# A change to a kernel

A Trainium2 kernel in raw Bass. Each change is traced through the code before it is run; then its result is given, and at the end why.

## The inputs

From the reference program:

~~~python
kernel_name = 'mk_seq_preln_d1_jaxref_r8_f4f777'
_drawn_inputs = setup_inputs
def setup_inputs(seed: int=0):
    np.random.seed(seed)
    _w = jnp.asarray
    def _L0_attn_setup():
        import jax, jax.numpy as jnp
        import numpy as np
        import math
        D = 128
        H = 16
        HEAD_D = D // H
        T = 256
        B = 4
        key = jax.random.key(seed)
        k1, k2, k3 = jax.random.split(key, 3)
        x = jax.random.normal(k1, (B, T, D), dtype=jnp.float32)
        w_attn = jax.random.normal(k2, (D, D + 2 * HEAD_D), dtype=jnp.float32) * (1.0 / math.sqrt(D))
        w_proj = jax.random.normal(k3, (D, D), dtype=jnp.float32) * (1.0 / math.sqrt(D))
        return {'x': x, 'w_attn': w_attn, 'w_proj': w_proj}
    _L0_attn_in = _L0_attn_setup()
    def _L0_ffn_setup():
        import jax, jax.numpy as jnp
        import numpy as np
        DIM = 128
        HEADS = 8
        NUM_EXPERTS = 8192
        NUM_KEYS = 32
        DIM_KEY = 64
        TOPK = 16
        def _rmsnorm(v, g):
            scale = jnp.sqrt(jnp.asarray(v.shape[-1], v.dtype))
            n = jnp.maximum(jnp.linalg.norm(v, axis=-1, keepdims=True), 1e-12)
            return v / n * g * scale
        key = jax.random.key(seed)
        ks = jax.random.split(key, 6)
        B, N = (2, 64)
        x = jax.random.normal(ks[0], (B, N, DIM), dtype=jnp.float32)
        gamma = jnp.ones((DIM,), dtype=jnp.float32)
        wq = jax.random.normal(ks[1], (2 * HEADS * DIM_KEY, DIM), dtype=jnp.float32) * 0.02
        keys = jax.random.normal(ks[2], (HEADS, NUM_KEYS, 2, DIM_KEY), dtype=jnp.float32) * 0.02
        table_down = jax.random.normal(ks[3], (NUM_EXPERTS, DIM), dtype=jnp.float32) * 0.02
        table_up = jax.random.normal(ks[4], (NUM_EXPERTS, DIM), dtype=jnp.float32) * 0.02
        return {'x': x, 'gamma': gamma, 'wq': wq, 'keys': keys, 'table_down': table_down, 'table_up': table_up}
    _L0_ffn_in = _L0_ffn_setup()
    _d = {'L0_attn_x': _L0_attn_in['x'], 'L0_attn_w_attn': _L0_attn_in['w_attn'], 'L0_attn_w_proj': _L0_attn_in['w_proj'], 'L0_ffn_gamma': _L0_ffn_in['gamma'], 'L0_ffn_wq': _L0_ffn_in['wq'], 'L0_ffn_keys': _L0_ffn_in['keys'], 'L0_ffn_table_down': _L0_ffn_in['table_down'], 'L0_ffn_table_up': _L0_ffn_in['table_up']}
    _x0 = _d['L0_attn_x']
    _d['L0_attn_x'] = jax.random.normal(jax.random.fold_in(jax.random.key(seed), 1), (16, 256, 128), dtype=_x0.dtype)
    del _x0
    return _d
def setup_inputs(seed=0):
    import zlib
    import numpy as np
    out = dict(_drawn_inputs(seed))
    spreads = {'L0_ffn_gamma': (1.0, 0.6)}
    factors = {'L0_ffn_wq': 8.0, 'L0_ffn_keys': 8.0, 'L0_ffn_table_down': 8.0, 'L0_ffn_table_up': 8.0}
    for name, (base, spread) in spreads.items():
        noise = np.random.default_rng([zlib.crc32(name.encode()), seed]).standard_normal(out[name].shape)
        drawn = base * np.exp(spread * noise) if base else spread * noise
        out[name] = jnp.asarray(drawn.astype(out[name].dtype))
    for name, factor in factors.items():
        out[name] = (out[name] * factor).astype(out[name].dtype)
    return out
~~~

## The kernel

This version passes the check below. Parts that the changes do not touch are left out, as marked.

~~~python
import concourse.bass as bass
from concourse import mybir
from contextlib import ExitStack
FP32 = mybir.dt.float32
BF16 = mybir.dt.bfloat16
FP16 = mybir.dt.float16
ALU = mybir.AluOpType
ACT = mybir.ActivationFunctionType
AX = mybir.AxisListType
P = 128
BATCHES, T, D = 16, 256, 128
TILES = T // P
H, HD = 16, 8
FH, KEYS, DK = 8, 32, 64
EXPERTS = KEYS * KEYS
CH = EXPERTS // P
TOPK = 16
LISTS = 2 * FH
LN_EPS = 1e-5
MASKED = -float(2 ** 100)
LOWEST = -3.0e38
SIM_PEAK = float(2 ** 15)
Q_PIECE = (0, 0, 0, 1, 1, 2)
K_PIECE = (0, 1, 2, 0, 1, 0)
STACK = len(Q_PIECE) * HD
PAIR_BLOCKS = ((0, 1, 16), (1, 1, 8), (2, 2, 5), (4, 4, 3), (8, 8, 1))
PAIRS = sum(na * nb for _, na, nb in PAIR_BLOCKS)
BANK = 512
MAX_STEPS = 12
def later(batch):
    return not isinstance(batch, int) or batch > 0
def held(eng, value):
    return value if isinstance(value, int) else eng.to_reg(value)
def build(nc, x, w_attn, w_proj, gamma, wq, keys, down, up, consts, out):
    ctx = ExitStack()
    with ctx:
        def sb(name, shape, dt=FP32):
            return ctx.enter_context(nc.sbuf_tensor(name, shape, dt))
        raised = {}
        def signal(name, per_batch=1):
            sem = ctx.enter_context(nc.semaphore(name))
            raised[sem] = per_batch
            return sem
        def at(sem, batch, n):
            return batch * raised[sem] + n
        def every(sem, batch):
            return at(sem, batch, raised[sem])
        y_scratch = nc.dram_tensor("y_scratch", (2 * HD, H, T), FP32, kind="Internal").ap()
        q_scratch = nc.dram_tensor("q_scratch", (P, 3, T), BF16, kind="Internal").ap()
        SEL = P + 2 * BANK + T
        ident = sb("ident", [P, P])
        cb = sb("cb", [P, SEL], BF16)
        ident_bf = cb[:, 0:P]
        mask_q = cb[:, P:P + BANK].rearrange("p (n k) -> p n k", k=P)
# ... lines 55 to 71 left out
        xhat_t = sb("xhat_t", [P, T])
        qk_piece = sb("qk_piece", [P, 3, 2 * T], BF16)
        qk_rest = sb("qk_rest", [P, 2 * T])
        v_next = sb("v_next", [P, TILES, HD])
        q_stack = sb("q_stack", [STACK + 1, H, T], BF16)
        k_stack = sb("k_stack", [STACK + 1, T], BF16)
        v_cols = sb("v_cols", [P, TILES, 32])
        late_scores = sb("late_scores", [P, H, T], BF16)
        halves = [sb("halves", [P, H, TILES, P], BF16)]
        row = late_scores[:, :, :].rearrange("p h t -> p (h t)")
        for w in (64, 32, 16, 8):
            halves.append(row[:, 0:H * TILES * w].rearrange("p (h j k) -> p h j k", h=H, j=TILES))
            row = row[:, H * TILES * w:]
        neg_max = sb("neg_max", [P, H, TILES])
        max_t = sb("max_t", [H * TILES, P], BF16)
        probs0 = sb("probs0", [P, H, T])
        probs1 = sb("probs1", [P, H, P])
        weighed = sb("weighed", [P, 2, BANK])
        y_in = sb("y_in", [P, 2, T])
        y_t = sb("y_t", [P, T])
        xres = sb("xres", [P, TILES, D])
        x2 = sb("x2", [P, TILES, D])
        x2_kept = sb("x2_kept", [P, TILES, D])
        stat2 = sb("stat2", [P, TILES, 6])
        mv2 = sb("mv2", [P, TILES, 2])
# ... lines 97 to 129 left out
        score = [ctx.enter_context(nc.psum_tensor(f"score{n}", [P, EXPERTS], FP32)) for n in range(2)]
        att = [ctx.enter_context(nc.psum_tensor(f"att{n}", [P, BANK], FP32)) for n in range(2)]
        misc = [ctx.enter_context(nc.psum_tensor(f"misc{n}", [P, BANK], FP32)) for n in range(2)]
        weights_in = signal("weights_in")
        consts_in = signal("consts_in")
        ones_in = signal("ones_in")
        setup_pool = signal("setup_pool", 4)
        setup_dve = signal("setup_dve")
        wkey_made = signal("wkey_made")
        wkey_read = signal("wkey_read")
        setup_done = signal("setup_done", 2)
        x_in = signal("x_in", 16)
        ln1_step = signal("ln1_step", 5)
# ... lines 143 to 147 left out
        v_made = signal("v_made")
        qk_high = signal("qk_high")
        qk_rest_made = signal("qk_rest_made")
        qk_middle = signal("qk_middle")
        qk_low = signal("qk_low")
        v_next_made = signal("v_next_made")
# ... lines 154 to 158 left out
        max_tp = signal("max_tp")
        max_t_made = signal("max_t_made")
        max_row_in = signal("max_row_in", 16)
        att_scores = signal("att_scores", MAX_STEPS)
        att_probs = signal("att_probs", MAX_STEPS)
        v_copied = signal("v_copied")
        av_made = signal("av_made")
        av_kept = signal("av_kept", 2)
        av_stored = signal("av_stored", 4 * 16)
        y_loaded = signal("y_loaded", 2 * 16)
        y_inverse = signal("y_inverse")
        y_t_made = signal("y_t_made")
        proj_made = signal("proj_made")
        xres_in = signal("xres_in", 16)
        x2_made = signal("x2_made")
        ln2_step = signal("ln2_step", 6)
# ... lines 175 to 188 left out
        SELECT = 3 * LISTS + len(PAIR_BLOCKS) + 1 + 3 * FH + 1
# ... lines 190 to 207 left out
        block = ctx.enter_context(nc.Block())
        def schedule(eng, prologue, iteration):
            prologue()
            iteration(0, d=False, f=True, a=True, p=True)
            with eng.Fori(1, BATCHES - 2) as i:
                iteration(i, d=True, f=True, a=True, p=True)
            iteration(BATCHES - 2, d=True, f=True, a=True, p=False)
            iteration(BATCHES - 1, d=True, f=True, a=False, p=False)
            iteration(BATCHES, d=True, f=False, a=False, p=False)
        @block.sync
        def _(eng):
# ... lines 219 to 226 left out
            def load_residual(b):
                value = held(eng, at(x2_made, b, 0))
                if later(b):
                    eng.wait_ge(setup_dve, 1)
                    eng.wait_ge(x2_made, value)
                eng.dma_start(xres[:, :, :], x_v[b]).then_inc(xres_in, 16)
            def stack_pieces(b):
                value = held(eng, every(qk_high, b))
                read = held(eng, at(stack_in, b, 0))
                used = held(eng, at(att_scores, b, 0))
                stored = held(eng, every(scratch_in, b))
                eng.wait_ge(qk_high, value)
                eng.wait_ge(qk_middle, value)
                eng.wait_ge(qk_low, value)
                if later(b):
                    eng.wait_ge(stack_in, read)
                eng.dma_start(q_scratch, qk_piece[:, :, 0:T]).then_inc(scratch_in, 16)
                if later(b):
                    eng.wait_ge(att_scores, used)
                eng.wait_ge(scratch_in, stored)
                view = q_scratch.rearrange("(h d) s t -> s d h t", d=HD)
                for c in range(len(Q_PIECE)):
                    rows = slice(c * HD, (c + 1) * HD)
                    eng.dma_start(q_stack[rows, :, :], view[Q_PIECE[c]]).then_inc(stack_in, 16)
                    eng.dma_start(k_stack[rows, :],
                                  qk_piece[D - 2 * HD:D - HD, K_PIECE[c], T:2 * T]).then_inc(stack_in, 16)
            def place_max_row(b):
                value = held(eng, every(max_t_made, b))
                used = held(eng, at(att_scores, b, 0))
                eng.wait_ge(max_t_made, value)
                if later(b):
                    eng.wait_ge(att_scores, used)
                row = q_stack[STACK:STACK + 1, :, :].rearrange("o h (j t) -> o (h j) t", t=P)
                eng.dma_start(row, max_t[:, :]).then_inc(max_row_in, 16)
            def spread_weighed(b):
                value = held(eng, every(av_kept, b))
                read = held(eng, at(y_loaded, b, 0))
                used = held(eng, at(y_t_made, b, 0))
                stored = held(eng, every(av_stored, b))
                eng.wait_ge(av_kept, value)
                if later(b):
                    eng.wait_ge(y_loaded, read)
                for g in range(4):
                    src = weighed[32 * g:32 * g + 2 * HD, :, :].rearrange("e n (h t) -> e (n h) t", t=T)
                    eng.dma_start(y_scratch[:, 4 * g:4 * g + 4, :], src).then_inc(av_stored, 16)
                if later(b):
                    eng.wait_ge(y_t_made, used)
                eng.wait_ge(av_stored, stored)
                for n in range(2):
                    src = y_scratch[n * HD:(n + 1) * HD, :, :].rearrange("d h t -> h d t")
                    eng.dma_start(y_in[:, n, :], src).then_inc(y_loaded, 16)
            def store(b):
                value = held(eng, every(fin_made, b))
                eng.wait_ge(setup_dve, 1)
                eng.wait_ge(fin_made, value)
                eng.dma_start(out_v[b], fin[:, :, :]).then_inc(out_stored, 16)
            def prologue():
                load_x(0)
                eng.dma_start(consts_f, consts).then_inc(consts_in, 16)
                eng.dma_start(ident[:, :], consts[:, 0:P]).then_inc(consts_in, 16)
                for dst, src in ((wa[:, :], w_attn), (wp[:, :], w_proj), (gam[:, :], gamma),
                                 (wqs[:, :], wq.rearrange("k l d -> k (l d)")), (keyt[:, :], keys), (wdt[:, :], down),
                                 (wu[:, :, :], up.rearrange("(c p) d -> p c d", p=P))):
                    eng.dma_start(dst, src).then_inc(weights_in, 16)
                eng.wait_ge(setup_dve, 3)
                eng.dma_start(k_stack[STACK:STACK + 1, :], ones_row).then_inc(ones_in, 16)
                load_x(1)
                stack_pieces(0)
                load_residual(0)
                place_max_row(0)
                spread_weighed(0)
                stack_pieces(1)
            def iteration(i, d, f, a, p):
                if p:
                    load_x(i + 2)
                if a:
                    load_residual(i + 1)
                    place_max_row(i + 1)
                    spread_weighed(i + 1)
                if d:
                    store(i - 1)
                if p:
                    stack_pieces(i + 2)
            schedule(eng, prologue, iteration)
            eng.wait_ge(out_stored, every(out_stored, BATCHES - 1))
        @block.gpsimd
        def _(eng):
            def rstd(b):
                eng.wait_ge(ln1_step, every(ln1_step, b))
                if later(b):
                    eng.wait_ge(xhat_made, at(xhat_made, b, 0))
                eng.tensor_tensor(rstd1[:, :], ln_tmp[:, :], half_neg[:, :], ALU.pow).then_inc(rstd1_made, 1)
            def qk_low_piece(b):
                eng.wait_ge(qk_middle, every(qk_middle, b))
                if later(b):
                    eng.wait_ge(stack_in, at(stack_in, b, 0))
                    eng.wait_ge(scratch_in, at(scratch_in, b, 0))
                eng.tensor_tensor(qk_piece[:, 2, :], qk_rest[:, :], qk_piece[:, 1, :],
                                  ALU.subtract).then_inc(qk_low, 1)
# ... lines 326 to 343 left out
                else:
                    eng.wait_ge(acc_added, at(acc_added, b, j * (FH - 1) + h - 1))
                    so_far = acc[:, j, :]
                eng.tensor_tensor(acc[:, j, :], so_far, prob[:, j * FH + h, :], ALU.add).then_inc(acc_added, 1)
            def prologue():
                eng.memset(half_neg[:, :], -0.5).then_inc(setup_pool, 1)
                eng.memset(v_cols[:, :, :], 0.0).then_inc(setup_pool, 1)
                eng.memset(all_ones[:, :], 1.0).then_inc(setup_pool, 1)
                eng.wait_ge(setup_pool, 3)
                eng.memset(v_cols[:, :, HD:2 * HD], 1.0).then_inc(setup_pool, 1)
                rstd(0)
                rstd(1)
                qk_low_piece(0)
                eng.wait_ge(unit_step, 3)
                eng.tensor_tensor(unit_inv[:, :], unit[:, :], half_neg[:, 0:1], ALU.pow).then_inc(unit_step, 1)
                qk_low_piece(1)
                scale(0)
                sim_low_piece(0, 0)
                sim_low_piece(0, 1)
# ... lines 363 to 387 left out
        def _(eng):
            def xhat_back(b):
                eng.wait_ge(xhat_tp, every(xhat_tp, b))
                if later(b):
                    eng.wait_ge(v_made, at(v_made, b, 0))
                eng.activation(xhat_t[:, :], misc[0][:, 0:T], ACT.Copy).then_inc(xhat_t_made, 1)
            def qk_high_piece(b):
                eng.wait_ge(qk_made, every(qk_made, b))
                if later(b):
                    eng.wait_ge(stack_in, at(stack_in, b, 0))
                    eng.wait_ge(scratch_in, at(scratch_in, b, 0))
                eng.activation(qk_piece[:, 0, :], misc[1][:, :], ACT.Copy).then_inc(qk_high, 1)
            def qk_middle_piece(b):
                eng.wait_ge(qk_rest_made, every(qk_rest_made, b))
                eng.activation(qk_piece[:, 1, :], qk_rest[:, :], ACT.Copy).then_inc(qk_middle, 1)
            def v_back(b):
                eng.wait_ge(v_made, every(v_made, b))
                if later(b):
                    eng.wait_ge(v_copied, at(v_copied, b, 0))
                eng.activation(v_next[:, :, :], misc[0][:, 0:TILES * HD].rearrange("p (j e) -> p j e", e=HD),
                               ACT.Copy).then_inc(v_next_made, 1)
            def copy_v(b):
                if later(b):
                    eng.wait_ge(av_made, at(av_made, b, 0))
                else:
                    eng.wait_ge(setup_pool, 4)
                eng.wait_ge(v_next_made, every(v_next_made, b))
                eng.activation(v_cols[:, :, 0:HD], v_next[:, :, :], ACT.Copy).then_inc(v_copied, 1)
            def max_scores_back(b, u):
                eng.wait_ge(max_scores, at(max_scores, b, u + 1))
                if u == 0 and later(b):
                    eng.wait_ge(max_step, at(max_step, b, 0))
                if u < 4:
                    dst = halves[0][:, 4 * u:4 * u + 4, 0, :]
                    src = att[u % 2][:, :].rearrange("p (h k) -> p h k", h=4)
                else:
                    dst = late_scores[:, 2 * (u - 4):2 * (u - 3), :].rearrange("p h k -> p (h k)")
                    src = att[u % 2][:, :]
                eng.activation(dst, src, ACT.Copy).then_inc(max_kept, 1)
            def max_back(b):
                eng.wait_ge(max_tp, every(max_tp, b))
                if later(b):
                    eng.wait_ge(max_row_in, at(max_row_in, b, 0))
                eng.activation(max_t[:, :], misc[0][0:H * TILES, 0:P], ACT.Copy).then_inc(max_t_made, 1)
            def att_exp(b, u):
                if u == 0 and later(b):
                    eng.wait_ge(av_made, at(av_made, b, 0))
                eng.wait_ge(att_scores, at(att_scores, b, u + 1))
                if u < 8:
                    dst = probs0[:, 2 * u:2 * u + 2, :].rearrange("p h t -> p (h t)")
                else:
                    dst = probs1[:, 4 * (u - 8):4 * (u - 7), :].rearrange("p h t -> p (h t)")
                eng.activation(dst, att[u % 2][:, :], ACT.Exp, scale=float(HD) ** -0.5).then_inc(att_probs, 1)
            def weighed_back(b):
                eng.wait_ge(av_made, every(av_made, b))
                if later(b):
                    eng.wait_ge(av_stored, at(av_stored, b, 0))
                for n in range(2):
                    eng.activation(weighed[:, n, :], att[n][:, :], ACT.Copy).then_inc(av_kept, 1)
            def copy_x2(b):
                eng.wait_ge(x2_made, every(x2_made, b))
                if later(b):
                    eng.wait_ge(fin_made, at(fin_made, b, 0))
                eng.activation(x2_kept[:, :, :], x2[:, :, :], ACT.Copy).then_inc(x2_copied, 1)
            def xn_back(b):
                eng.wait_ge(xn_tp, every(xn_tp, b))
                if later(b):
                    eng.wait_ge(hidden, at(hidden, b, 0))
                    eng.wait_ge(sim_made, at(sim_made, b, 0))
                eng.activation(xn_t[:, :], misc[0][:, 0:T], ACT.Copy).then_inc(xn_t_made, 1)
            def sim_back(b, j):
                eng.wait_ge(sim_made, at(sim_made, b, j + 1))
                if later(b):
                    eng.wait_ge(select_step, at(select_step, b, 0))
                    eng.wait_ge(sim_low, at(sim_low, b, 0))
                eng.activation(sim[:, j, :], misc[1 - j][:, :], ACT.Copy).then_inc(sim_kept, 1)
            def sim_high_piece(b, j):
                eng.wait_ge(sim_kept, at(sim_kept, b, j + 1))
                if later(b):
                    eng.wait_ge(piece_tp, at(piece_tp, b, 0))
                v = sim[:, j, :].rearrange("p (h k) -> p h k", h=FH)
                eng.activation(pieces[:, j, :, 0, :], v, ACT.Copy).then_inc(sim_high, 1)
            def pieces_back(b, j):
                eng.wait_ge(piece_tp, at(piece_tp, b, j + 1))
                if later(b):
                    eng.wait_ge(scores_made, at(scores_made, b, 0))
                eng.activation(pieces_t[:, j, :, :].rearrange("p h t -> p (h t)"),
                               misc[j][:, :].bitcast(FP16), ACT.Copy).then_inc(piece_t_made, 1)
            def activate(b, n):
                eng.wait_ge(hidden, at(hidden, b, n + 1))
# ... lines 478 to 494 left out
            def pair_probs(b, j, h):
                g = j * FH + h
                eng.wait_ge(scores_made, at(scores_made, b, g + 1))
                if later(b):
                    eng.wait_ge(acc_added, at(acc_added, b - 1, j * (FH - 1) + max(h, 1)))
                elif g == 0:
                    eng.wait_ge(setup_dve, 3)
                    eng.wait_ge(norms_made, 1)
                eng.activation(prob[:, g, :], score[g % 2][:, :], ACT.Exp, bias=neg_lse[:, j, h:h + 1],
                               scale=unit[:, :]).then_inc(prob_made, 1)
            def prologue():
                xhat_back(0)
                qk_high_piece(0)
                v_back(0)
                copy_v(0)
                qk_middle_piece(0)
                xhat_back(1)
                for u in range(MAX_STEPS):
                    max_scores_back(0, u)
                max_back(0)
                for u in range(MAX_STEPS):
                    att_exp(0, u)
                weighed_back(0)
                qk_high_piece(1)
                v_back(1)
                qk_middle_piece(1)
                xn_back(0)
                sim_back(0, 0)
                sim_back(0, 1)
                sim_high_piece(0, 0)
                sim_high_piece(0, 1)
            def iteration(i, d, f, a, p):
# ... lines 527 to 564 left out
                if a:
                    att_exp(i + 1, 10)
                    att_exp(i + 1, 11)
                if f:
                    pair_probs(i, 0, 2)
                    pair_probs(i, 0, 3)
                if a:
                    weighed_back(i + 1)
                if p:
                    qk_middle_piece(i + 2)
                if f:
                    for h in range(4, FH):
                        pair_probs(i, 0, h)
                    log_sum(i, 1)
# ... lines 579 to 598 left out
        def _(eng):
# ... lines 600 to 621 left out
            def qk_remainder(b):
                eng.wait_ge(qk_high, every(qk_high, b))
                eng.wait_ge(qk_made, every(qk_made, b))
                if later(b):
                    eng.wait_ge(qk_low, at(qk_low, b, 0))
                eng.tensor_tensor(qk_rest[:, :], misc[1][:, :], qk_piece[:, 0, :],
                                  ALU.subtract).then_inc(qk_rest_made, 1)
            def fold_max(b, first, last):
                if first == 0:
# ... lines 631 to 643 left out
                    eng.wait_ge(max_tp, at(max_tp, b, 0))
                eng.tensor_reduce(neg_max[:, :, :], halves[4][:, :, :, :], AX.X, ALU.max,
                                  negate=True).then_inc(max_step, 1)
            def make_y(b):
                if later(b):
                    eng.wait_ge(proj_made, at(proj_made, b, 0))
                eng.wait_ge(y_loaded, every(y_loaded, b))
                eng.reciprocal(y_t[:, :], y_in[:, 1, :]).then_inc(y_inverse, 1)
                eng.wait_ge(y_inverse, every(y_inverse, b))
                eng.tensor_tensor(y_t[:, :], y_in[:, 0, :], y_t[:, :], ALU.mult).then_inc(y_t_made, 1)
            def make_x2(b):
                eng.wait_ge(proj_made, every(proj_made, b))
                eng.wait_ge(xres_in, every(xres_in, b))
                if later(b):
                    eng.wait_ge(x2_copied, at(x2_copied, b, 0))
                if later(b):
                    eng.wait_ge(xn_made, at(xn_made, b, 0))
                eng.tensor_tensor(x2[:, :, :].rearrange("p j d -> p (j d)"),
                                  xres[:, :, :].rearrange("p j d -> p (j d)"),
                                  att[1][:, 0:TILES * D], ALU.add).then_inc(x2_made, 1)
                eng.wait_ge(x2_made, every(x2_made, b))
                if later(b):
                    eng.wait_ge(scale2_made, at(scale2_made, b, 0))
                for j in range(TILES):
                    eng.bn_stats(stat2[:, j, :], x2[:, j, :]).then_inc(ln2_step, 1)
                value = held(eng, at(ln2_step, b, TILES))
                eng.wait_ge(setup_dve, 1)
                eng.wait_ge(ln2_step, value)
                for j in range(TILES):
                    eng.bn_aggr(mv2[:, j, :], stat2[:, j, :]).then_inc(ln2_step, 1)
                eng.wait_ge(ln2_step, at(ln2_step, b, 2 * TILES))
                eng.tensor_scalar(bounded[:, :], mv2[:, :, 1], LN_EPS, 1e-24 / D, ALU.add,
                                  ALU.mult).then_inc(ln2_step, 1)
                eng.wait_ge(ln2_step, at(ln2_step, b, 2 * TILES + 1))
                eng.tensor_tensor(bounded[:, :], mv2[:, :, 1], bounded[:, :], ALU.max).then_inc(ln2_step, 1)
            def make_xn(b):
                eng.wait_ge(scale2_made, every(scale2_made, b))
                eng.wait_ge(ln2_step, every(ln2_step, b))
                if later(b):
                    eng.wait_ge(xn_tp, at(xn_tp, b, 0))
                for j in range(TILES):
                    eng.tensor_scalar(xn[:, j, :], x2[:, j, :], mv2[:, j, 0:1], scale2[:, j:j + 1],
                                      ALU.subtract, ALU.mult).then_inc(xn_made, 1)
# ... lines 687 to 749 left out
            def sum_best(b, j):
                eng.wait_ge(exps_made, at(exps_made, b, j + 1))
                eng.tensor_reduce(total[:, j, :], exps[:, j, :, :], AX.X, ALU.add).then_inc(total_made, 1)
            def log_sum_exp(b, j):
                if later(b):
                    eng.wait_ge(prob_made, at(prob_made, b, 0))
                eng.wait_ge(log_made, at(log_made, b, j + 1))
                eng.scalar_tensor_tensor(neg_lse[:, j, :], best[:, j, :, 0], neg_unit[:, :],
                                         log_total[:, j, :], ALU.mult, ALU.subtract).then_inc(lse_step, 1)
                eng.wait_ge(select_step, at(select_step, b, (j + 1) * SELECT))
                eng.wait_ge(lse_step, at(lse_step, b, j + 1))
                eng.scalar_tensor_tensor(cut_arg[:, j, :], cut[:, j, :], unit[:, :],
                                         neg_lse[:, j, :], ALU.mult, ALU.add).then_inc(cut_arg_made, 1)
            def mask(b, j, h):
                g = j * FH + h
                if h == 0:
                    eng.wait_ge(cut_prob_made, at(cut_prob_made, b, j + 1))
                eng.wait_ge(prob_made, at(prob_made, b, g + 1))
                eng.scalar_tensor_tensor(prob[:, g, :], prob[:, g, :], cut_prob[:, j, h:h + 1], prob[:, g, :],
                                         ALU.is_ge, ALU.mult).then_inc(prob_masked, 1)
# ... lines 770 to 816 left out
            def iteration(i, d, f, a, p):
                if f:
                    select_keys(i, 0)
                    select_pairs(i, 0)
                if a:
                    fold_max(i + 1, 0, 1)
                if f:
                    sum_best(i, 0)
                if a:
                    fold_max(i + 1, 1, 6)
                if d:
                    gate(i - 1, 0)
                    gate(i - 1, 1)
                if p:
                    ln1(i + 2)
                if f:
                    log_sum_exp(i, 0)
                if p:
                    make_xhat(i + 2)
                if f:
                    select_keys(i, 1)
                if d:
                    finish(i - 1)
                if f:
                    select_pairs(i, 1)
                    mask(i, 0, 0)
                    mask(i, 0, 1)
                if p:
                    qk_remainder(i + 2)
                if f:
                    sum_best(i, 1)
                    for h in range(2, 7):
                        mask(i, 0, h)
                if a:
                    make_y(i + 1)
                if f:
                    mask(i, 0, 7)
                    log_sum_exp(i, 1)
                if a:
                    make_x2(i + 1)
                if f:
                    mask(i, 1, 0)
                if a:
                    make_xn(i + 1)
                if f:
                    for h in range(1, FH):
                        mask(i, 1, h)
            schedule(eng, prologue, iteration)
        @block.tensor
        def _(eng):
            def fold_keys():
                eng.wait_ge(weights_in, 7 * 16)
                for l in range(LISTS):
                    ins = eng.matmul(misc[1][:, l * KEYS:(l + 1) * KEYS], wqs[:, l * D:(l + 1) * D],
                                     keyt[:, l * KEYS:(l + 1) * KEYS], start=True, stop=True)
                ins.then_inc(wkey_made, 1)
            def two_transposes(bank, src, sig):
                for j in range(TILES):
                    ins = eng.transpose(bank[:, j * P:(j + 1) * P], src[:, j, :], ident[:, :])
                ins.then_inc(sig, 1)
            def xhat_transpose(b, reader, of_batch):
                eng.wait_ge(xhat_made, every(xhat_made, b))
                eng.wait_ge(reader, every(reader, of_batch))
                two_transposes(misc[0], xhat, xhat_tp)
            def project_qkv(b, reader, of_batch):
                eng.wait_ge(xhat_t_made, every(xhat_t_made, b))
                eng.wait_ge(reader, every(reader, of_batch))
                eng.matmul(misc[1][:, 0:T], wa[:, 0:D], xhat_t[:, :], start=True, stop=True)
                eng.matmul(misc[1][:, T:2 * T], wa[:, 2 * HD:D + 2 * HD], xhat_t[:, :],
                           start=True, stop=True).then_inc(qk_made, 1)
                for j in range(TILES):
                    ins = eng.matmul(misc[0][:, j * HD:(j + 1) * HD], xhat_t[:, j * P:(j + 1) * P],
                                     wa[:, D + HD:D + 2 * HD], start=True, stop=True)
                ins.then_inc(v_made, 1)
            def scores_for_max(b, u):
                if u == 0:
                    if later(b):
                        eng.wait_ge(av_kept, at(av_kept, b, 0))
                    eng.wait_ge(stack_in, every(stack_in, b))
                elif u == 1:
                    if later(b):
                        eng.wait_ge(x2_made, at(x2_made, b, 0))
                else:
                    eng.wait_ge(max_kept, at(max_kept, b, u - 1))
                bank = att[u % 2]
                nh, nk, h0, j = (4, P, 4 * u, 0) if u < 4 else (2, T, 2 * (u - 4), 1)
                for n in range(nh):
                    eng.matmul(bank[:, n * nk:(n + 1) * nk], q_stack[0:STACK, h0 + n, j * P:(j + 1) * P],
                               k_stack[0:STACK, 0:nk], start=n == 0, stop=False)
                late = bank[:, :].rearrange("p (n k) -> p n k", k=nk)[:, :, nk - P:nk]
                ins = eng.matmul(late, ident_bf, mask_q[:, 0:nh, :], start=False, stop=True)
                ins.then_inc(max_scores, 1)
            def max_transpose(b):
                eng.wait_ge(max_step, every(max_step, b))
                if later(b):
                    eng.wait_ge(piece_t_made, at(piece_t_made, b - 1, 1))
                else:
                    eng.wait_ge(xhat_t_made, at(xhat_t_made, b + 1, 1))
                eng.transpose(misc[0][0:H * TILES, 0:P], neg_max[:, :, :].rearrange("p h j -> p (h j)"),
                              ident[:, :]).then_inc(max_tp, 1)
            def scores_for_probs(b, u):
                if u == 0:
                    eng.wait_ge(max_row_in, every(max_row_in, b))
                    if not later(b):
                        eng.wait_ge(ones_in, 16)
                if u < 2:
                    eng.wait_ge(max_kept, every(max_kept, b))
                else:
                    eng.wait_ge(att_probs, at(att_probs, b, u - 1))
                bank = att[u % 2]
                if u < 8:
                    nq, k, q = T, k_stack[:, 0:P], q_stack[:, 2 * u:2 * u + 2, :]
                else:
                    nq, k, q = P, k_stack[:, P:T], q_stack[:, 4 * (u - 8):4 * (u - 7), P:T]
                eng.matmul(bank[:, :], k, q, start=True, stop=False)
                early = bank[:, :].rearrange("p (n t) -> p n t", t=nq)[:, :, 0:P]
                eng.matmul(early, ident_bf, mask_t[:, 0:BANK // nq, :], start=False, stop=True).then_inc(att_scores, 1)
            def weigh_values(b):
                eng.wait_ge(v_copied, every(v_copied, b))
                eng.wait_ge(att_probs, every(att_probs, b))
                for n in range(2):
                    for g in range(4):
                        h = 4 * g + 2 * n
                        eng.matmul(att[n][32 * g:32 * g + 32, :], v_cols[:, 0, :], probs0[:, h:h + 2, :],
                                   start=True, stop=False)
                    for g in range(4):
                        h = 4 * g + 2 * n
                        late = att[n][32 * g:32 * g + 32, :].rearrange("p (h t) -> p h t", t=T)[:, :, P:T]
                        ins = eng.matmul(late, v_cols[:, 1, :], probs1[:, h:h + 2, :], start=False, stop=True)
                ins.then_inc(av_made, 1)
            def project_y(b):
                eng.wait_ge(y_t_made, every(y_t_made, b))
                for j in range(TILES):
                    ins = eng.matmul(att[1][:, j * D:(j + 1) * D], y_t[:, j * P:(j + 1) * P], wp[:, :],
                                     start=True, stop=True)
                ins.then_inc(proj_made, 1)
            def xn_transpose(b, reader, of_batch):
                eng.wait_ge(xn_made, every(xn_made, b))
                eng.wait_ge(reader, every(reader, of_batch))
                two_transposes(misc[0], xn, xn_tp)
            def key_scores(b, reader, of_batch):
                eng.wait_ge(reader, every(reader, of_batch))
                eng.wait_ge(xn_t_made, every(xn_t_made, b))
                for j in range(TILES):
                    eng.matmul(misc[1 - j][:, :], xn_t[:, j * P:(j + 1) * P], wkey[:, :],
                               start=True, stop=True).then_inc(sim_made, 1)
            def hidden_chunks(b, n):
                if later(b):
                    eng.wait_ge(gated, at(gated, b - 1, n + 1))
                for c in range(4 * n, 4 * n + 4):
                    ins = eng.matmul(score[n][:, (c % 4) * T:(c % 4 + 1) * T], wdt[:, c * P:(c + 1) * P],
                                     xn_t[:, :], start=True, stop=True)
                ins.then_inc(hidden, 1)
            def piece_transposes(b, j):
                eng.wait_ge(sim_kept, every(sim_kept, b))
# ... lines 972 to 977 left out
            def pair_scores(b, j, h):
                g = j * FH + h
                if h == 0:
                    eng.wait_ge(piece_t_made, at(piece_t_made, b, j + 1))
                if g < 2:
                    eng.wait_ge(act_made, at(act_made, b, g + 1))
                else:
                    eng.wait_ge(prob_made, at(prob_made, b, g - 1))
                for half in range(2):
                    cols = slice(half * BANK, (half + 1) * BANK)
                    ins = eng.matmul(score[g % 2][:, cols], pieces_t[:, j, h, :], sel[:, cols],
                                     start=True, stop=True)
                ins.then_inc(scores_made, 1)
            def acc_transposes(b, j):
                eng.wait_ge(prob_made, at(prob_made, b, TILES * FH - 1 + j))
                eng.wait_ge(acc_added, at(acc_added, b, (FH - 1) * (j + 1)))
                for c in range(CH):
                    ins = eng.transpose(score[j][:, c * P:(c + 1) * P], acc[:, j, c * P:(c + 1) * P], ident[:, :])
                ins.then_inc(acc_tp, 1)
            def expert_output(b, j, of_batch):
                eng.wait_ge(piece_t_made, every(piece_t_made, of_batch))
                eng.wait_ge(gated, at(gated, b, j + 1))
                for c in range(CH):
                    ins = eng.matmul(misc[1][:, j * D:(j + 1) * D], gated_t[:, c, j * P:(j + 1) * P],
                                     wu[:, c, :], start=c == 0, stop=c == CH - 1)
                ins.then_inc(down_made, 1)
            def prologue():
                eng.wait_ge(consts_in, 32)
                xhat_transpose(0, setup_pool, 0)
                fold_keys()
                project_qkv(0, wkey_read, 0)
                eng.wait_ge(unit_step, 1)
                eng.matmul(score[0][:, 0:BANK], all_ones[:, :], wkey_sq[:, :], start=True,
                           stop=True).then_inc(norms_made, 1)
                xhat_transpose(1, v_next_made, 0)
                eng.wait_ge(setup_dve, 3)
                for u in range(MAX_STEPS):
                    scores_for_max(0, u)
                max_transpose(0)
                for u in range(MAX_STEPS):
                    scores_for_probs(0, u)
                weigh_values(0)
                project_qkv(1, qk_rest_made, 0)
                project_y(0)
                eng.wait_ge(setup_done, 2)
                xn_transpose(0, v_next_made, 1)
                key_scores(0, qk_rest_made, 1)
            def iteration(i, d, f, a, p):
                if a:
                    for u in range(MAX_STEPS):
# ... lines 1028 to 1061 left out
                if a:
                    scores_for_probs(i + 1, 8)
                    scores_for_probs(i + 1, 9)
                if f:
                    pair_scores(i, 0, 2)
                if a:
                    scores_for_probs(i + 1, 10)
                    scores_for_probs(i + 1, 11)
                if f:
                    pair_scores(i, 0, 3)
                if a:
                    weigh_values(i + 1)
                if f:
                    for h in range(4, FH):
                        pair_scores(i, 0, h)
                    pair_scores(i, 1, 0)
                    pair_scores(i, 1, 1)
                if a:
                    project_y(i + 1)
                if f:
                    pair_scores(i, 1, 2)
                if a:
                    xn_transpose(i + 1, v_next_made if p else max_t_made, i + 2 if p else i + 1)
                if f:
                    pair_scores(i, 1, 3)
                    pair_scores(i, 1, 4)
                if a:
                    key_scores(i + 1, qk_rest_made if p else fin_made, i + 2 if p else i - 1)
                if f:
# ... lines 1091 to 1093 left out
def constants():
# ... lines 1095 to 1098 left out
    masks = [np.tile(tri, (1, 4)), np.tile(tri.T, (1, 4))]
# ... lines 1100 to 1103 left out
def kernel(L0_attn_x, L0_attn_w_attn, L0_attn_w_proj, L0_ffn_gamma, L0_ffn_wq, L0_ffn_keys,
# ... lines 1105 to 1121 left out
    args = [nc.dram_tensor(n, a.shape, mybir.dt.from_np(a.dtype), kind="ExternalInput").ap()
            for n, a in arrays.items()]
    out = nc.dram_tensor("out", (BATCHES, T, D), FP32, kind="ExternalOutput").ap()
# ... lines 1125 to 1128 left out
~~~

## The check

Each version is built for the chip and then run in the instruction-level simulator with its race detector on. The run must end, and the outputs must be finite and agree with the reference within bounds. A version can fail by a data race, a semaphore race, a deadlock, NaN or inf, wrong values, a read of memory that it has not written, or a refusal by the build. The simulator fills memory that was never written with NaN and refuses most reads of bytes that still belong to an earlier tile.

## Change 1, to the kernel above

~~~diff
--- before.py
+++ after.py
@@ -45,7 +45,6 @@
             return batch * raised[sem] + n
         def every(sem, batch):
             return at(sem, batch, raised[sem])
-        y_scratch = nc.dram_tensor("y_scratch", (2 * HD, H, T), FP32, kind="Internal").ap()
         q_scratch = nc.dram_tensor("q_scratch", (P, 3, T), BF16, kind="Internal").ap()
         SEL = P + 2 * BANK + T
         ident = sb("ident", [P, P])
@@ -75,7 +74,8 @@
         v_next = sb("v_next", [P, TILES, HD])
         q_stack = sb("q_stack", [STACK + 1, H, T], BF16)
         k_stack = sb("k_stack", [STACK + 1, T], BF16)
-        v_cols = sb("v_cols", [P, TILES, 32])
+        v_blocks = sb("v_blocks", [P, TILES, 4 * (32 + HD)])
+        one_blocks = sb("one_blocks", [P, 4 * (32 + HD)])
         late_scores = sb("late_scores", [P, H, T], BF16)
         halves = [sb("halves", [P, H, TILES, P], BF16)]
         row = late_scores[:, :, :].rearrange("p h t -> p (h t)")
@@ -86,8 +86,6 @@
         max_t = sb("max_t", [H * TILES, P], BF16)
         probs0 = sb("probs0", [P, H, T])
         probs1 = sb("probs1", [P, H, P])
-        weighed = sb("weighed", [P, 2, BANK])
-        y_in = sb("y_in", [P, 2, T])
         y_t = sb("y_t", [P, T])
         xres = sb("xres", [P, TILES, D])
         x2 = sb("x2", [P, TILES, D])
@@ -133,7 +131,7 @@
         weights_in = signal("weights_in")
         consts_in = signal("consts_in")
         ones_in = signal("ones_in")
-        setup_pool = signal("setup_pool", 4)
+        setup_pool = signal("setup_pool", 5)
         setup_dve = signal("setup_dve")
         wkey_made = signal("wkey_made")
         wkey_read = signal("wkey_read")
@@ -163,9 +161,6 @@
         att_probs = signal("att_probs", MAX_STEPS)
         v_copied = signal("v_copied")
         av_made = signal("av_made")
-        av_kept = signal("av_kept", 2)
-        av_stored = signal("av_stored", 4 * 16)
-        y_loaded = signal("y_loaded", 2 * 16)
         y_inverse = signal("y_inverse")
         y_t_made = signal("y_t_made")
         proj_made = signal("proj_made")
@@ -258,23 +253,6 @@
                     eng.wait_ge(att_scores, used)
                 row = q_stack[STACK:STACK + 1, :, :].rearrange("o h (j t) -> o (h j) t", t=P)
                 eng.dma_start(row, max_t[:, :]).then_inc(max_row_in, 16)
-            def spread_weighed(b):
-                value = held(eng, every(av_kept, b))
-                read = held(eng, at(y_loaded, b, 0))
-                used = held(eng, at(y_t_made, b, 0))
-                stored = held(eng, every(av_stored, b))
-                eng.wait_ge(av_kept, value)
-                if later(b):
-                    eng.wait_ge(y_loaded, read)
-                for g in range(4):
-                    src = weighed[32 * g:32 * g + 2 * HD, :, :].rearrange("e n (h t) -> e (n h) t", t=T)
-                    eng.dma_start(y_scratch[:, 4 * g:4 * g + 4, :], src).then_inc(av_stored, 16)
-                if later(b):
-                    eng.wait_ge(y_t_made, used)
-                eng.wait_ge(av_stored, stored)
-                for n in range(2):
-                    src = y_scratch[n * HD:(n + 1) * HD, :, :].rearrange("d h t -> h d t")
-                    eng.dma_start(y_in[:, n, :], src).then_inc(y_loaded, 16)
             def store(b):
                 value = held(eng, every(fin_made, b))
                 eng.wait_ge(setup_dve, 1)
@@ -294,7 +272,6 @@
                 stack_pieces(0)
                 load_residual(0)
                 place_max_row(0)
-                spread_weighed(0)
                 stack_pieces(1)
             def iteration(i, d, f, a, p):
                 if p:
@@ -302,7 +279,6 @@
                 if a:
                     load_residual(i + 1)
                     place_max_row(i + 1)
-                    spread_weighed(i + 1)
                 if d:
                     store(i - 1)
                 if p:
@@ -347,10 +323,12 @@
                 eng.tensor_tensor(acc[:, j, :], so_far, prob[:, j * FH + h, :], ALU.add).then_inc(acc_added, 1)
             def prologue():
                 eng.memset(half_neg[:, :], -0.5).then_inc(setup_pool, 1)
-                eng.memset(v_cols[:, :, :], 0.0).then_inc(setup_pool, 1)
+                eng.memset(v_blocks[:, :, :], 0.0).then_inc(setup_pool, 1)
+                eng.memset(one_blocks[:, :], 0.0).then_inc(setup_pool, 1)
                 eng.memset(all_ones[:, :], 1.0).then_inc(setup_pool, 1)
-                eng.wait_ge(setup_pool, 3)
-                eng.memset(v_cols[:, :, HD:2 * HD], 1.0).then_inc(setup_pool, 1)
+                eng.wait_ge(setup_pool, 4)
+                eng.memset(one_blocks[:, :].rearrange("p (m w) -> p m w", m=4)[:, :, 0:HD],
+                           1.0).then_inc(setup_pool, 1)
                 rstd(0)
                 rstd(1)
                 qk_low_piece(0)
@@ -410,9 +388,11 @@
                 if later(b):
                     eng.wait_ge(av_made, at(av_made, b, 0))
                 else:
-                    eng.wait_ge(setup_pool, 4)
+                    eng.wait_ge(setup_pool, 5)
                 eng.wait_ge(v_next_made, every(v_next_made, b))
-                eng.activation(v_cols[:, :, 0:HD], v_next[:, :, :], ACT.Copy).then_inc(v_copied, 1)
+                eng.activation(v_blocks[:, :, :].rearrange("p j (m w) -> p j m w", m=4)[:, :, :, 0:HD],
+                               v_next[:, :, :].unsqueeze(2).broadcast_to([P, TILES, 4, HD]),
+                               ACT.Copy).then_inc(v_copied, 1)
             def max_scores_back(b, u):
                 eng.wait_ge(max_scores, at(max_scores, b, u + 1))
                 if u == 0 and later(b):
@@ -438,12 +418,6 @@
                 else:
                     dst = probs1[:, 4 * (u - 8):4 * (u - 7), :].rearrange("p h t -> p (h t)")
                 eng.activation(dst, att[u % 2][:, :], ACT.Exp, scale=float(HD) ** -0.5).then_inc(att_probs, 1)
-            def weighed_back(b):
-                eng.wait_ge(av_made, every(av_made, b))
-                if later(b):
-                    eng.wait_ge(av_stored, at(av_stored, b, 0))
-                for n in range(2):
-                    eng.activation(weighed[:, n, :], att[n][:, :], ACT.Copy).then_inc(av_kept, 1)
             def copy_x2(b):
                 eng.wait_ge(x2_made, every(x2_made, b))
                 if later(b):
@@ -514,7 +488,6 @@
                 max_back(0)
                 for u in range(MAX_STEPS):
                     att_exp(0, u)
-                weighed_back(0)
                 qk_high_piece(1)
                 v_back(1)
                 qk_middle_piece(1)
@@ -568,8 +541,6 @@
                 if f:
                     pair_probs(i, 0, 2)
                     pair_probs(i, 0, 3)
-                if a:
-                    weighed_back(i + 1)
                 if p:
                     qk_middle_piece(i + 2)
                 if f:
@@ -647,10 +618,10 @@
             def make_y(b):
                 if later(b):
                     eng.wait_ge(proj_made, at(proj_made, b, 0))
-                eng.wait_ge(y_loaded, every(y_loaded, b))
-                eng.reciprocal(y_t[:, :], y_in[:, 1, :]).then_inc(y_inverse, 1)
+                eng.wait_ge(av_made, every(av_made, b))
+                eng.reciprocal(y_t[:, :], misc[0][:, T:2 * T]).then_inc(y_inverse, 1)
                 eng.wait_ge(y_inverse, every(y_inverse, b))
-                eng.tensor_tensor(y_t[:, :], y_in[:, 0, :], y_t[:, :], ALU.mult).then_inc(y_t_made, 1)
+                eng.tensor_tensor(y_t[:, :], misc[0][:, 0:T], y_t[:, :], ALU.mult).then_inc(y_t_made, 1)
             def make_x2(b):
                 eng.wait_ge(proj_made, every(proj_made, b))
                 eng.wait_ge(xres_in, every(xres_in, b))
@@ -845,21 +816,22 @@
                     qk_remainder(i + 2)
                 if f:
                     sum_best(i, 1)
-                    for h in range(2, 7):
+                    for h in range(2, 5):
                         mask(i, 0, h)
                 if a:
                     make_y(i + 1)
+                if f:
+                    mask(i, 0, 5)
+                if a:
+                    make_x2(i + 1)
+                if f:
+                    mask(i, 0, 6)
+                if a:
+                    make_xn(i + 1)
                 if f:
                     mask(i, 0, 7)
                     log_sum_exp(i, 1)
-                if a:
-                    make_x2(i + 1)
-                if f:
-                    mask(i, 1, 0)
-                if a:
-                    make_xn(i + 1)
-                if f:
-                    for h in range(1, FH):
+                    for h in range(FH):
                         mask(i, 1, h)
             schedule(eng, prologue, iteration)
         @block.tensor
@@ -891,7 +863,7 @@
             def scores_for_max(b, u):
                 if u == 0:
                     if later(b):
-                        eng.wait_ge(av_kept, at(av_kept, b, 0))
+                        eng.wait_ge(att_probs, at(att_probs, b, 0))
                     eng.wait_ge(stack_in, every(stack_in, b))
                 elif u == 1:
                     if later(b):
@@ -931,19 +903,25 @@
                 eng.matmul(bank[:, :], k, q, start=True, stop=False)
                 early = bank[:, :].rearrange("p (n t) -> p n t", t=nq)[:, :, 0:P]
                 eng.matmul(early, ident_bf, mask_t[:, 0:BANK // nq, :], start=False, stop=True).then_inc(att_scores, 1)
-            def weigh_values(b):
-                eng.wait_ge(v_copied, every(v_copied, b))
-                eng.wait_ge(att_probs, every(att_probs, b))
-                for n in range(2):
-                    for g in range(4):
-                        h = 4 * g + 2 * n
-                        eng.matmul(att[n][32 * g:32 * g + 32, :], v_cols[:, 0, :], probs0[:, h:h + 2, :],
-                                   start=True, stop=False)
-                    for g in range(4):
-                        h = 4 * g + 2 * n
-                        late = att[n][32 * g:32 * g + 32, :].rearrange("p (h t) -> p h t", t=T)[:, :, P:T]
-                        ins = eng.matmul(late, v_cols[:, 1, :], probs1[:, h:h + 2, :], start=False, stop=True)
-                ins.then_inc(av_made, 1)
+            def weigh_values(b, j, reader, of_batch):
+                if j == 0:
+                    eng.wait_ge(v_copied, every(v_copied, b))
+                    eng.wait_ge(reader, every(reader, of_batch))
+                    eng.wait_ge(att_probs, at(att_probs, b, 8))
+                else:
+                    eng.wait_ge(att_probs, every(att_probs, b))
+                for m in range(4):
+                    for n in range(2):
+                        for g in range(4):
+                            block = (one_blocks[:, :] if n else v_blocks[:, j, :])[:, 32 * m:32 * m + 32]
+                            rows = misc[0][32 * g:32 * g + 32, n * T:(n + 1) * T]
+                            if j == 0:
+                                eng.matmul(rows, block, probs0[:, 4 * g + m, :], start=m + n == 0, stop=False)
+                            else:
+                                ins = eng.matmul(rows[:, P:T], block, probs1[:, 4 * g + m, :], start=False,
+                                                 stop=m + n == 4)
+                if j == 1:
+                    ins.then_inc(av_made, 1)
             def project_y(b):
                 eng.wait_ge(y_t_made, every(y_t_made, b))
                 for j in range(TILES):
@@ -1016,8 +994,9 @@
                 max_transpose(0)
                 for u in range(MAX_STEPS):
                     scores_for_probs(0, u)
-                weigh_values(0)
                 project_qkv(1, qk_rest_made, 0)
+                weigh_values(0, 0, v_next_made, 1)
+                weigh_values(0, 1, v_next_made, 1)
                 project_y(0)
                 eng.wait_ge(setup_done, 2)
                 xn_transpose(0, v_next_made, 1)
@@ -1065,23 +1044,23 @@
                 if f:
                     pair_scores(i, 0, 2)
                 if a:
+                    weigh_values(i + 1, 0, v_next_made if p else max_t_made, i + 2 if p else i + 1)
                     scores_for_probs(i + 1, 10)
                     scores_for_probs(i + 1, 11)
                 if f:
                     pair_scores(i, 0, 3)
                 if a:
-                    weigh_values(i + 1)
+                    weigh_values(i + 1, 1, v_next_made if p else max_t_made, i + 2 if p else i + 1)
                 if f:
                     for h in range(4, FH):
                         pair_scores(i, 0, h)
-                    pair_scores(i, 1, 0)
-                    pair_scores(i, 1, 1)
                 if a:
                     project_y(i + 1)
                 if f:
-                    pair_scores(i, 1, 2)
-                if a:
-                    xn_transpose(i + 1, v_next_made if p else max_t_made, i + 2 if p else i + 1)
+                    for h in range(3):
+                        pair_scores(i, 1, h)
+                if a:
+                    xn_transpose(i + 1, y_t_made, i + 1)
                 if f:
                     pair_scores(i, 1, 3)
                     pair_scores(i, 1, 4)
~~~

### Trace

1. The hunks in order.
- `y_scratch` goes. `v_cols` becomes `v_blocks` [P,2,160] and `one_blocks` [P,160]. `weighed` and `y_in` go.
- `setup_pool` goes from 4 to 5 per batch. `av_kept`, `av_stored` and `y_loaded` go.
- SP: `spread_weighed` and its calls go.
- Pool prologue: five memsets, with a wait for 4.
- ACT: `copy_v` writes four copies; `weighed_back` goes.
- DVE: `make_y` reads `misc[0]`; `make_y`, `make_x2` and `make_xn` move among the masks.
- PE: `scores_for_max` waits on `att_probs`. `weigh_values` splits by `j` and writes `misc[0]`. `project_y` moves, and `xn_transpose` gets the reader `y_t_made`.

2. Space and names. The new SBUF tensors cost 1280 + 640 bytes per partition. The removed ones free 256 (`v_cols`), 4096 (`weighed`) and 2048 (`y_in`), so use falls. The local name `block` inside `weigh_values` shadows the outer block only in that function.

3. Geometry. 160 columns as `(m w)`, m=4, give w=40. Values sit at 40m..40m+7. The stationary slice is 32m..32m+31.
- m=0: values at slice columns 0..7; the next group starts at 40, outside.
- m=1: slice 32..63, values 40..47, slice columns 8..15.
- m=3: slice 96..127, values 120..127, slice columns 24..31; the m=2 group, 80..87, is outside.

Output row is therefore 32g + 8m + d, which is (4g+m)*8+d, head-major. The old gather wrote `y_in` from `d h t -> h d t`, the same order. The moving operand is head `4*g+m` in both `probs0` and `probs1`. `one_blocks` puts the denominator on the same eight rows. The layouts agree.

4. Are the zero columns and ones written before the first read? Pool writes half_neg, v_blocks, one_blocks and all_ones, increments to 4, waits for 4, then writes the ones at `[:, :, 0:HD]`, making 5. `copy_v(0)` waits for `setup_pool` 5, so its writes follow the zero memset. PE's first `xhat_transpose(0, setup_pool, 0)` waits for `every` = 5, which covers `one_blocks`. `v_copied` covers `v_blocks`. Any literal wait on `setup_pool` inside the omitted prologue lines is not shown.

5. `copy_v` operands. Destination [P,2,4,8]; source `unsqueeze(2).broadcast_to` the same shape with a step of 0 on m. Both have three free dims, SBUF to SBUF on ScalarE. For later batches `av_made` at(b,0) ensures both halves of the previous batch have read `v_blocks`, since the increment is on the last matmul of j=1 and the Trainium skill's TensorE page says matmuls complete in program order.

6. PSUM bits. With j=0, m=0, n=0, g=0..3 each has start=True on 32 rows of `misc[0]` columns 0..255. By the Trainium skill's PSUM page this clears the written bits of the whole 2 KiB bank on that quadrant. Does n=1, which never has start, add to old data? Its first matmul, m=0, n=1, finds columns 256..511 clear and overwrites. m=1, n=0 then adds on columns 0..255. No later start occurs, so nothing is cleared midway. j=1 adds only on query columns 128..255 of each half. `stop=m + n == 4` is true only for m=3, n=1; the same page says the last flag has no observable effect on hardware. The sum over m puts zeros on other heads' rows, and exponentials are finite. The values hold.

7. Does anything touch `misc[0]` between j=0 and j=1? The printed PE lines between are `scores_for_probs` 10 and 11 (att banks) and `pair_scores(i, 0, 3)` (score bank). In the prologue nothing is between. DVE waits for `av_made`, which is only on j=1, so it cannot read a half sum or collide.

8. Previous owner of `misc[0]`. In a middle trip, i=5, `weigh_values(6, 0, v_next_made, 7)` waits until `v_back(7)` has emptied the v projection. The max transpose of batch 6 was read by `max_back(6)`, and PE had passed `max_row_in` for batch 6 in `scores_for_probs(6, 0)`. At i=14 the reader is `max_t_made` of batch 15. In the prologue `project_qkv(1, ...)` now precedes `weigh_values(0, 0, v_next_made, 1)`, and `v_back(1)` does not wait for DVE's remainder of batch 1, so no cycle is there.

9. Next owner. `xn_transpose(i + 1, y_t_made, i + 1)` waits for the second DVE read, which itself waited for `y_inverse`. In the prologue the reader stays `v_next_made`, 1; is the `make_y(0)` read unordered? `project_y(0)` stands before it on PE and waits for `y_t_made`. That wait closes it.

10. Attention banks without `weighed_back`. `scores_for_max(b, 0)` waits for 12b of `att_probs`: all exponentials of b-1 have read both banks. u=1 waits for `x2_made`, covering the projection in `att[1]`. `project_y(b)` writes `att[1]` after `y_t_made`, hence after `av_made`, hence after all twelve exponentials.

11. `probs0` and `probs1`. j=0 waits for 12b+8: steps 0..7 fill heads 0..15 of `probs0`. j=1 waits for all 12. `att_exp(b, 0)` still waits for the previous `av_made`. `scores_for_probs(b, 10)` waits for 9 exponentials. No overlap.

12. `make_y` operands. The reciprocal has one PSUM input; the multiply has one PSUM input and SBUF `y_t`. That is within VectorE's limit of one PSUM tensor. `y_t` is rewritten only after `proj_made` of the previous batch.

13. Waits lost with the SP block. `load_residual`, `place_max_row`, `stack_pieces` and `store` each carry their own waits (`x2_made`, `att_scores`, `stack_in`, `fin_made`), so none leaned on the removed ones.

14. Cycles from the moves. `make_y(i+1)` now follows `mask(i,0,4)` and needs the ACT exponentials and PE, which wait for `prob_made`, not for masks of batch i. `make_x2(i+1)` follows `mask(i,0,5)`; `project_y(i+1)` needs `pair_scores(i,0,7)`, i.e. `prob_made` 16i+6. `pair_probs` waits for adds of batch i-1 only. No cycle there.

15. `make_xn(i+1)` now stands before `mask(i,0,7)` and waits for `scale2_made`, raised by Pool's `scale`. If Pool issued `scale(i+1)` behind the add of head 7 of tile 0, Pool would wait for that mask and DVE for Pool. Pool's iteration is left out, so this stays open. Masks 5 and 6 are issued before `make_xn`, so a `scale` placed before the head 7 add is safe.

16. A second open placement: PE holds `scores_for_probs(i+1, 10)` behind `v_next_made` of i+2, so `v_back(i+2)` must precede `att_exp(i+1, 10)` on ACT. It is not in the printed lines from there to `log_sum(i, 1)`; it lies in omitted lines before or after. The prologue puts it between the high and middle pieces, and the middle piece is printed shortly after.

17. Weighing. Layout, written bits, bank ownership and buffer reuse all close on printed waits. The riskiest new access is DVE's read of `misc[0]`, ordered before by `av_made` and after by `y_t_made`. The only remaining danger is a deadlock through the two omitted placements, which no printed line establishes. The forecast is a pass, with deadlock as the main alternative.

Verdict before the run: it passes the check (chance of passing: 73 in 100).

### Result

The version passed the check.

## Why change 1 passed

A near version failed with a data race:

~~~text
PsumBankConflict: PSUM bank conflict (core 0): Activation READ(misc0) and the earlier PE WRITE(misc0) both use PSUM bank 6, partitions 0-31, and nothing orders them: the earlier instruction is PE instruction #74 and engine Activation is only synchronized with PE instructions through #70.
Prior Instruction I-2852 :  PE Matmult out=[dt.float32@misc0_set+8:[[512, 128], [1, 8]]] in=[dt.float32@wa_set+136:[[144, 128], [1, 8]], dt.float32@xhat_t_set+128:[[256, 128], [1, 128]]] start_tensor_calc=True stop_tensor_calc=True tile_size=(128, 128) tile_position=(0, 0)  update:S[v_made]++1
[cut]
~~~

From that version to this one:

~~~diff
--- before.py
+++ after.py
@@ -487,8 +487,8 @@
                     max_scores_back(0, u)
                 max_back(0)
+                for u in range(MAX_STEPS):
+                    att_exp(0, u)
                 qk_high_piece(1)
                 v_back(1)
-                for u in range(MAX_STEPS):
-                    att_exp(0, u)
                 qk_middle_piece(1)
                 xn_back(0)
@@ -920,5 +920,5 @@
                             else:
                                 ins = eng.matmul(rows[:, P:T], block, probs1[:, 4 * g + m, :], start=False,
-                                                 stop=m == 3)
+                                                 stop=m + n == 4)
                 if j == 1:
                     ins.then_inc(av_made, 1)
@@ -993,7 +993,7 @@
                     scores_for_max(0, u)
                 max_transpose(0)
-                project_qkv(1, qk_rest_made, 0)
                 for u in range(MAX_STEPS):
                     scores_for_probs(0, u)
+                project_qkv(1, qk_rest_made, 0)
                 weigh_values(0, 0, v_next_made, 1)
                 weigh_values(0, 1, v_next_made, 1)
~~~

The near version broke at the prologue's hand-over of `misc[0]` after the max transpose. `max_back(0)` on ACT reads `misc[0][0:H * TILES, 0:P]`, 32 partitions, and `project_qkv(1, qk_rest_made, 0)` then overwrites the same bank. Its own waits, `xhat_t_made` and `qk_rest_made`, say nothing about that read.

What orders them is its position after `scores_for_probs(0, u)`. Step u=0 waits for `max_row_in`; SP raises it by a DMA issued after `max_t_made`, which `max_back(0)` raises.

The near version put the projection straight after `max_transpose(0)`. Its message names the write `update:S[v_made]++1` at `misc0_set+8` as PE #74, with ACT synchronized through #70. Counted through the printed PE prologue, 25 instructions stand before the score steps, which add 44, so #70 is the max transpose. Four matmuls follow (two for q and k, two for v), so #74 is the second v matmul. A reader synchronized through #70 and touching partitions 0-31 is `max_back(0)`, which waits for `max_tp` and reads 32 rows.

ACT's order had to move too. With PE in the present order, `qk_high_piece(1)` and `v_back(1)` before `att_exp(0, u)` would wait for `qk_made` and `v_made` behind scores that need `att_probs` (not run). The third difference, the `stop` flag, orders nothing.

The rule is in the message and in the Trainium skill's PSUM page: two engines on one bank and quadrant need an order.

On a chip. No chip run of this version is shown, and a pass in the simulator leaves that open.

The trace in hindsight. The forecast was right. Step 8 decided it, through "PE had passed `max_row_in` for batch 6". It applied that to a middle trip; for the prologue it checked the place of `project_qkv(1, ...)` only against a cycle, not against the read in `max_back(0)`, which is where the near version failed. Steps 15 and 16 rested on left-out Pool and ACT lines; the pass settles both in the simulator: neither placement deadlocks.

To carry over. When a projection or other PSUM writer is moved across score steps in a prologue, find which wait orders it after the bank's last reader on another engine; it may belong to a neighbouring call, not to the writer.
